# A change to a kernel

A Trainium2 kernel in raw Bass. Each change is traced through the code before it is run; then its result is given, and at the end why.

## The inputs

From the reference program:

~~~python
kernel_name = 'mk_gnn_ffn_d2_gnn_r32_6ed72a'
~~~

The reference program's inputs, by name, type and shape:

~~~text
x: float32 [3125, 256]
src: int32 [50000]
dst: int32 [50000]
edge_attr_3: float32 [50000, 3]
edge_type_64: int32 [50000]
L0_gnn_query_emb: float32 [256]
L0_gnn_Wq: float32 [256, 256]
L0_gnn_bq: float32 [256]
L0_gnn_Wk: float32 [256, 256]
L0_gnn_bk: float32 [256]
L0_gnn_Wv: float32 [256, 256]
L0_gnn_bv: float32 [256]
L0_gnn_rel_w: float32 [64, 64]
L0_gnn_Wo: float32 [256, 256]
L0_gnn_bo: float32 [256]
L0_gnn_gamma: float32 [256]
L0_gnn_beta: float32 [256]
L0_ffn_attention_mask: float32 [8, 1, 1, 128]
L0_ffn_wr: float32 [256, 1]
L0_ffn_br: float32 [1]
L0_ffn_w1: float32 [256, 1024]
L0_ffn_b1: float32 [1024]
L0_ffn_w2: float32 [1024, 256]
L0_ffn_b2: float32 [256]
L1_gnn_lin_src_w0: float32 [64, 64]
L1_gnn_lin_src_w1: float32 [64, 64]
L1_gnn_lin_dst_w0: float32 [64, 64]
L1_gnn_lin_dst_w1: float32 [64, 64]
L1_gnn_tp1_w00: float32 [64, 64]
L1_gnn_tp1_w11: float32 [64, 64]
L1_gnn_tp1_w01: float32 [64, 64]
L1_gnn_tp1_w10: float32 [64, 64]
L1_gnn_tp2_w00: float32 [64, 64]
L1_gnn_tp2_w11: float32 [64, 64]
L1_gnn_tp2_w01: float32 [64, 64]
L1_gnn_tp2_w10: float32 [64, 64]
L1_gnn_lin_hidden_w0: float32 [64, 64]
L1_gnn_lin_hidden_w1: float32 [64, 64]
L1_gnn_lin_scalar_w: float32 [64, 64]
L1_ffn_Wr: float32 [256, 8]
L1_ffn_W1s: float32 [256, 1024]
L1_ffn_b1s: float32 [1024]
L1_ffn_W2s: float32 [1024, 256]
L1_ffn_b2s: float32 [256]
L1_ffn_W1p: float32 [8, 256, 1024]
L1_ffn_b1p: float32 [8, 1024]
L1_ffn_W2p: float32 [8, 1024, 256]
L1_ffn_b2p: float32 [8, 256]
~~~

## The kernel

This version passes the check below. Parts that the changes do not touch are left out, as marked.

~~~python
from contextlib import ExitStack
import numpy as np
import concourse.bass as bass
from concourse import mybir
ALU = mybir.AluOpType
ACT = mybir.ActivationFunctionType
F32 = mybir.dt.float32
BF16 = mybir.dt.bfloat16
I32 = mybir.dt.int32
U32 = mybir.dt.uint32
AX = mybir.AxisListType
ds = bass.ds
N = 3125
E = 50000
D = 256
P = 125
NT = N // P
# ... lines 18 to 21 left out
EP = 128
U = 4
CH = U * P
SORT_STEPS = E // CH
T = -(-((E + NT * (EP - 1)) // EP) // (2 * U)) * 2 * U
STEPS = T // U
# ... lines 28 to 44 left out
        self.nc, self.ctx = nc, ctx
# ... lines 46 to 52 left out
class Chain:
    def __init__(self, eng, sem):
        self.eng, self.sem, self.n = eng, sem, 0
    def __call__(self, ins):
        self.n += 1
        ins.then_inc(self.sem, 1)
# ... lines 59 to 89 left out
def build_sort(nc, m, a):
    with ExitStack() as ctx:
# ... lines 92 to 103 left out
        with ExitStack() as c1:
            def sb1(name, shape, dt=F32):
                return c1.enter_context(nc.sbuf_tensor(name, shape, dt))
# ... lines 107 to 113 left out
            ps = [c1.enter_context(nc.psum_tensor(f"ps_f{i}", [P, 512], F32)) for i in range(8)]
# ... lines 115 to 181 left out
        with ExitStack() as c1:
            sem1 = Sems(nc, c1)
            ps_hist = c1.enter_context(nc.psum_tensor("ps_hist", [P, 512], F32))
            ps_sum = c1.enter_context(nc.psum_tensor("ps_sum", [P, 512], F32))
            ps_pre = c1.enter_context(nc.psum_tensor("ps_pre", [P, 512], F32))
# ... lines 187 to 195 left out
            s_ch = sem1("s_pre_ch")
            s_sum = sem1("s_sum")
            block = c1.enter_context(nc.Block())
            @block.vector
            def _(dve):
                def hot(step, b):
                    dve.tensor_tensor(lo_hot[b][:, :, :], m.iota[0:P, None, 0:P].to_broadcast([P, U, P]),
                                      lo[:, ds(step * U, U), None].to_broadcast([P, U, P]), ALU.is_equal
                                      ).then_inc(s_made, 1)
                hot(0, 0)
                hot(1, 1)
                with dve.Fori(1, SORT_STEPS // 2) as it:
                    for b in range(2):
                        dve.wait_ge(s_used, 2 * it + b - 1)
                        hot(2 * it + b, b)
                ch = Chain(dve, s_ch)
                dve.wait_ge(s_hist, 1)
                ch(dve.tensor_copy(hist[:, :], ps_hist[:, 0:NT]))
                dve.wait_ge(s_sum, 1)
# ... lines 215 to 225 left out
                ch(dve.tensor_reduce(of_tile[:, :], passed[:, :, :], AX.X, ALU.add))
                ch(dve.tensor_scalar(of_tile[:, :], of_tile[:, :], float(NT - 1), None, ALU.min))
                ch(dve.tensor_copy(m.node_tile[0:1, 0:T], of_tile[:, :]))
            @block.tensor
            def _(pe):
                def count(step, b, start_, stop_):
                    for u in range(U):
                        last = pe.matmul(ps_hist[:, 0:NT], lo_hot[b][:, u, :], hi_hot[:, step * U + u, :],
# ... lines 234 to 238 left out
                count(0, 0, True, False)
                pe.wait_ge(s_made, 2)
                count(1, 1, False, False)
                with pe.Fori(1, SORT_STEPS // 2) as it:
                    for b in range(2):
                        pe.wait_ge(s_made, 2 * it + b + 1)
                        count(2 * it + b, b, False, False)
                pe.wait_ge(s_used, SORT_STEPS)
                pe.sem_inc(s_hist, 1)
                pe.wait_ge(s_ch, 1)
                pe.matmul(ps_sum[:, 0:NT], m.ones[0:P, 0:P], hist[:, :], start=True, stop=True)
                pe.matmul(ps_pre[:, 0:NT], m.after[0:P, 0:P], hist[:, :], start=True, stop=True).then_inc(s_sum, 1)
        with ExitStack() as c1:
            sem1 = Sems(nc, c1)
            def sb1(name, shape, dt=F32):
                return c1.enter_context(nc.sbuf_tensor(name, shape, dt))
# ... lines 255 to 263 left out
            ps_dst = [c1.enter_context(nc.psum_tensor(f"ps_dst{b}", [P, 512], F32)) for b in range(2)]
            ps_lo = [c1.enter_context(nc.psum_tensor(f"ps_lo{b}", [P, 512], F32)) for b in range(2)]
            ps_base = [c1.enter_context(nc.psum_tensor(f"ps_base{b}", [P, 512], F32)) for b in range(2)]
            ps_cnt = [c1.enter_context(nc.psum_tensor(f"ps_cnt{b}", [P, 512], F32)) for b in range(2)]
# ... lines 268 to 282 left out
            def _(sp):
                sp.sem_inc(s_rows, 2)
# ... lines 285 to 290 left out
            def _(pe):
                def spread(s, it, b):
                    pe.wait_ge(s_rowl[b], 16 * it + 16)
                    if not (known(s) and s < 2):
# ... lines 295 to 317 left out
            def _(dve):
# ... lines 319 to 324 left out
                dve.sem_inc(s_run, 1)
                dve.sem_inc(s_place, 1)
                dve.wait_ge(s_mask, 5)
                def prepare(s, b):
                    dve.wait_ge(s_rows, s + 3)
                    if not (known(s) and s < 1):
# ... lines 331 to 343 left out
                def settle(s, it, b):
# ... lines 345 to 349 left out
                    dve.tensor_reduce(base[b][:, :], picked[b][:, :, :], AX.X, ALU.add).then_inc(s_base, 1)
                    dve.wait_ge(s_base, s + 1)
                    dve.wait_ge(s_rank, s + 1)
                    if not (known(it) and it < 1):
# ... lines 354 to 367 left out
            def _(act):
                def pack(s, it, b):
                    if not known(it):
# ... lines 371 to 378 left out
            def _(pool):
                with pool.Fori(0, SORT_STEPS // 2) as it:
                    for b in range(2):
                        s = 2 * it + b
                        pool.wait_ge(s_place, s + 2)
                        pool.sem_inc(s_go, 1)
                        pool.wait_ge(s_recs, s + 1)
                        pool.sem_inc(s_go, 1)
# ... lines 387 to 393 left out
def build_reload(nc, m):
    with ExitStack() as ctx:
        sem = Sems(nc, ctx)
        s_rec = [sem(f"s_recl{i}") for i in range(4)]
        s_ch = sem("s_vec")
# ... lines 399 to 409 left out
        def _(act):
            for i in range(1, 4, 2):
                act.dma_start(m.rec[:, cut[i]:cut[i + 1], :], view[:, cut[i]:cut[i + 1], :]).then_inc(s_rec[i], 16)
            act.wait_ge(s_ch, 3)
            act.activation(n2[:, :], n2[:, :], ACT.Sqrt).then_inc(s_sq, 1)
        @block.vector
        def _(dve):
            for i in range(4):
                dve.wait_ge(s_rec[i], 16)
            ch = Chain(dve, s_ch)
# ... lines 420 to 422 left out
            ch(dve.tensor_reduce(n2[:, :], sq[:, :, :], AX.X, ALU.add))
            dve.wait_ge(s_sq, 1)
            ch(dve.tensor_scalar(n2[:, :], n2[:, :], 1e-12, None, ALU.add))
            ch(dve.reciprocal(n2[:, :], n2[:, :]))
            ch(dve.tensor_tensor(m.unit[:, :, :], vec, n2[:, :, None].to_broadcast([EP, TX, 3]), ALU.mult))
            ch(dve.tensor_tensor(sq[:, :, :], m.unit[:, :, :], m.unit[:, :, :], ALU.mult))
            ch(dve.tensor_reduce(m.unit2[:, :], sq[:, :, :], AX.X, ALU.add))
@stage
def layer_norm(nc, m, tag, x, y, gamma=None, beta=None):
    with ExitStack() as ctx:
# ... lines 433 to 438 left out
        s_ch = sem(f"s_ch_{tag}")
        block = ctx.enter_context(nc.Block())
        @block.vector
        def _(dve):
# ... lines 443 to 446 left out
            ch = Chain(dve, s_ch)
# ... lines 448 to 455 left out
            ch(dve.reciprocal(rs[:, :], rs[:, :]))
# ... lines 457 to 462 left out
        def _(act):
            act.wait_ge(s_ch, 5)
            act.activation(rs[:, :], rs[:, :], ACT.Sqrt).then_inc(s_sq, 1)
@stage
def add_all(nc, tag, pairs):
    with ExitStack() as ctx:
        s_ch = Sems(nc, ctx)(f"s_add_{tag}")
        block = ctx.enter_context(nc.Block())
        @block.vector
        def _(dve):
            ch = Chain(dve, s_ch)
# ... lines 474 to 476 left out
def project(nc, m, tag, prepare, weights, width, finish, keep=None, halves=2, own=0):
    NW = len(weights)
    with ExitStack() as ctx:
# ... lines 480 to 482 left out
        ps_t = ctx.enter_context(nc.psum_tensor(f"ps_t_{tag}", [128, 6, 256], F32))
        ps_o = ctx.enter_context(nc.psum_tensor(f"ps_o_{tag}", [128, 6, 256], F32))
# ... lines 485 to 492 left out
        def _(dve):
            dve.sem_inc(s_tr, 1)
            with dve.Fori(0, NG) as g:
                count = [0]
                def ch(ins):
                    count[0] += 1
                    ins.then_inc(s_own, 1)
                    dve.wait_ge(s_own, g * own + count[0])
                dve.wait_ge(s_tr, g + 1)
                prepare(dve, g, rows, ch).then_inc(s_prep, 1)
                for c in range(NW):
                    dve.wait_ge(s_mm, NW * g + c + 1)
                    finish(dve, g, c, ps_o[0:P, 0:G, 0:width], ch).then_inc(s_fin, 1)
                assert count[0] == own
        @block.tensor
        def _(pe):
            pe.sem_inc(s_evac, 1)
            pe.sem_inc(s_fin, 1)
            with pe.Fori(0, NG) as g:
# ... lines 512 to 519 left out
                for c, w in enumerate(weights):
                    pe.wait_ge(s_fin, NW * g + c + 1)
                    for u in range(G):
                        for k in range(halves):
                            last = pe.matmul(ps_o[0:P, u, 0:width], rows_t[:, u, k, :], w[:, k, :],
# ... lines 525 to 536 left out
def known(s):
    return isinstance(s, int)
@stage
def build_scores(nc, m):
    with ExitStack() as ctx:
# ... lines 542 to 544 left out
        R = 4
        idx = [sb(f"a_idx{r}", [EP, U], U32) for r in range(R)]
        k_rows = [m.spare[:, r * U * D:(r + 1) * U * D].rearrange("p (u d) -> p u d", u=U) for r in range(R)]
        hot = [sb(f"a_hot{b}", [EP, U, P], BF16) for b in range(2)]
# ... lines 549 to 553 left out
        ps_q = [ctx.enter_context(nc.psum_tensor(f"a_psq{b}", [EP, U, D], F32)) for b in range(2)]
        ps_t = [ctx.enter_context(nc.psum_tensor(f"a_pst{b}", [128, 2, U, EP], BF16)) for b in range(2)]
        ps_r = [ctx.enter_context(nc.psum_tensor(f"a_psr{b}", [EP, 2 * U, HD], F32)) for b in range(2)]
# ... lines 557 to 564 left out
        s_prod = sem("a_prod")
        s_sum = sem("a_sum")
        block = ctx.enter_context(nc.Block())
        @block.gpsimd
        def _(pool):
            def gather(s, r):
                pool.wait_ge(s_idx, s + 1)
                pool.sem_inc(s_go, 1)
                if not (known(s) and s < R):
                    pool.wait_ge(s_kmod, s - R + 1)
                    pool.sem_inc(s_go, 1)
# ... lines 576 to 581 left out
            with pool.Fori(1, STEPS // R) as it:
# ... lines 583 to 585 left out
        def _(act):
            def index(s, r):
                act.activation(idx[r][:, :], m.src[:, ds(s * U, U)], ACT.Copy).then_inc(s_idx, 1)
            def turned(s, b):
                act.wait_ge(s_tr, s + 1)
                if not (known(s) and s < 2):
# ... lines 592 to 598 left out
            with act.Fori(1, STEPS // R) as it:
# ... lines 600 to 604 left out
        def _(pe):
            def turn(s, b):
                pe.wait_ge(s_hot, s + 1)
                if not (known(s) and s < 2):
                    pe.wait_ge(s_ev, s - 1)
                for u in range(U):
                    pe.transpose(ps_t[b][0:P, 0, u, :], hot[b][:, u, :], m.ident_b[:, :])
                    last = pe.transpose(ps_t[b][0:NREL, 1, u, :], rel_hot[b][:, u, :], m.ident_b[:, :])
                last.then_inc(s_tr, 1)
            def expand(s, b):
                pe.wait_ge(s_ev, s + 1)
                if not (known(s) and s < 2):
                    pe.wait_ge(s_prod, s - 1)
                for u in range(U):
                    j = pe.value_load(m.node_tile[0:1, ds(s * U + u, 1)], min_val=0, max_val=NT - 1)
# ... lines 620 to 625 left out
            with pe.Fori(0, (STEPS - 2) // 2) as it:
# ... lines 627 to 629 left out
            expand(STEPS - 1, 1)
        @block.vector
        def _(dve):
            def make(s, b):
                if not (known(s) and s < 2):
                    dve.wait_ge(s_tr, s - 1)
                dve.tensor_tensor(hot[b][:, :, :], m.iota[:, None, 0:P].to_broadcast([EP, U, P]),
# ... lines 637 to 640 left out
            def score(s, it, r):
# ... lines 642 to 644 left out
                dve.wait_ge(s_sum, s + 1)
# ... lines 646 to 649 left out
                dve.tensor_tensor(prod[b][:, :, :], kmod[b][:, :, :], ps_q[b][:, :, :], ALU.mult).then_inc(s_prod, 1)
                dve.wait_ge(s_prod, s + 1)
                dve.tensor_reduce(m.s[:, ds(s * U, U), :].rearrange("p u h -> p (u h)"),
                                  prod[b].rearrange("p u (h d) -> p (u h) d", h=H), AX.X, ALU.add).then_inc(s_sum, 1)
            dve.sem_inc(s_sum, 1)
            make(0, 0)
            make(1, 1)
            with dve.Fori(0, STEPS // R - 1) as it:
# ... lines 658 to 660 left out
            for r in range(R):
                if r < R - 2:
                    make(STEPS - R + r + 2, r % 2)
                score(STEPS - R + r, STEPS // R - 1, r)
@stage
def build_weights(nc, m):
    with ExitStack() as ctx:
# ... lines 668 to 679 left out
        spare = m.agg[0:1, :, :].rearrange("p j c -> p (j c)")
        er = spare[:, 0:4 * W].rearrange("p (c w) -> p c w", c=4)
        link = sb("x_link", [1, W + H])
        both = spare[:, 4 * W:6 * W].rearrange("p (c w) -> p c w", c=2)
# ... lines 684 to 688 left out
        NBK = -(-W // 512)
        ps_a = ctx.enter_context(nc.psum_tensor("x_psa", [128, NBK * 512], F32))
        ps_b = ctx.enter_context(nc.psum_tensor("x_psb", [128, NBK * 512], F32))
        s_ch = sem("x_ch")
# ... lines 693 to 698 left out
        def _(dve):
            ch = Chain(dve, s_ch)
# ... lines 701 to 704 left out
            ch(dve.tensor_copy(st[:, :], ps_a[:, 0:W]))
# ... lines 706 to 719 left out
            ch(dve.tensor_copy(ends_t[:, :], ps_a[0:4 * NBLK, 0:128]))
# ... lines 721 to 738 left out
            ch(dve.tensor_copy(cc.rearrange("p c b -> p (c b)"), ps_a[:, 0:2 * NBLK]))
# ... lines 740 to 751 left out
        def _(pe):
            flat = m.s[:, 0:T, :].rearrange("p t h -> p (t h)")
            dflat = dst4.rearrange("p t h -> p (t h)")
            pe.wait_ge(s_ch, marks["dst4"])
            for b in range(NBLK):
                c = slice(b * 128, (b + 1) * 128)
                pe.transpose(ps_a[:, c], flat[:, c], m.ident[:, :])
                last = pe.transpose(ps_b[:, c], dflat[:, c], m.ident[:, :])
            last.then_inc(s_pe, 1)
            pe.wait_ge(s_ch, marks["ends"])
            pe.transpose(ps_a[0:4 * NBLK, 0:128], ends.rearrange("p c b -> p (c b)"), m.ident[:, :]).then_inc(s_pe, 1)
            pe.wait_ge(s_d[3], 16)
            pe.transpose(ps_a[:, 0:2 * NBLK], carry_t[:, :], m.ident[0:2 * NBLK, 0:2 * NBLK]).then_inc(s_pe, 1)
            pe.wait_ge(s_ch, marks["max"])
# ... lines 766 to 770 left out
        def _(sp):
            sp.wait_ge(s_ch, marks["ends_t"])
# ... lines 773 to 775 left out
            sp.wait_ge(s_ch, marks["carry"])
# ... lines 777 to 780 left out
        def _(act):
            act.wait_ge(s_ch, marks["sub"])
            act.activation(m.s[:, 0:T, :], m.s[:, 0:T, :], ACT.Exp).then_inc(s_fin, 1)
@stage
def build_values(nc, m):
    WD = D + H
    with ExitStack() as ctx:
# ... lines 788 to 790 left out
        R = 4
        idx = [sb(f"b_idx{r}", [EP, U], U32) for r in range(R)]
        v_rows = [sb(f"b_v{r}", [EP, U, D]) for r in range(R)]
        hot = [sb(f"b_hot{b}", [EP, U, P]) for b in range(2)]
        msg = [sb(f"b_msg{b}", [EP, U, WD]) for b in range(2)]
        ps = [ctx.enter_context(nc.psum_tensor(f"b_ps{i}", [P, 512], F32)) for i in range(2 * U)]
# ... lines 797 to 799 left out
        s_msg = sem("b_msg")
# ... lines 801 to 805 left out
        def _(pool):
            def gather(s, r):
                pool.wait_ge(s_idx, s + 1)
                pool.sem_inc(s_go, 1)
                if not (known(s) and s < R):
                    pool.wait_ge(s_msg, s - R + 1)
                    pool.sem_inc(s_go, 1)
# ... lines 813 to 818 left out
            with pool.Fori(1, STEPS // R) as it:
# ... lines 820 to 822 left out
        def _(act):
# ... lines 824 to 827 left out
            with act.Fori(1, STEPS // R) as it:
                for r in range(R):
                    act.wait_ge(s_msg, R * it + r - R + 1)
                    index(R * it + r, r)
        @block.tensor
        def _(pe):
            def body(s, b):
                pe.wait_ge(s_msg, s + 1)
                if not (known(s) and s < 2):
                    pe.wait_ge(s_add, s - 1)
                for u in range(U):
                    last = pe.matmul(ps[b * U + u][:, 0:WD], hot[b][:, u, :], msg[b][:, u, :], start=True, stop=True)
# ... lines 840 to 842 left out
            with pe.Fori(1, STEPS // 2) as it:
# ... lines 844 to 846 left out
        def _(dve):
            def make(s, it, r):
                b = r % 2
                if not (known(s) and s < 2):
                    dve.wait_ge(s_mm, s - 1)
                dve.tensor_tensor(hot[b][:, :, :], m.iota[:, None, 0:P].to_broadcast([EP, U, P]),
                                  m.rec[:, ds(s * U, U), R_LO:R_LO + 1].to_broadcast([EP, U, P]), ALU.is_equal)
                dve.tensor_copy(msg[b][:, :, D:WD], m.s[:, ds(s * U, U), :])
                dve.wait_ge(s_v[r], 16 * U * it + 16 * U)
                dve.tensor_tensor(msg[b][:, :, 0:D].rearrange("p u (h d) -> p u h d", h=H),
                                  v_rows[r].rearrange("p u (h d) -> p u h d", h=H),
                                  m.s[:, ds(s * U, U), :, None].to_broadcast([EP, U, H, HD]), ALU.mult
                                  ).then_inc(s_msg, 1)
            def add(s, b):
                dve.wait_ge(s_mm, s + 1)
                for u in range(U):
                    j = dve.value_load(m.node_tile[0:1, ds(s * U + u, 1)], min_val=0, max_val=NT - 1)
                    if not (known(s) and s == 0 and u == 0):
                        dve.wait_ge(s_zero, s * U + u + 1)
                    last = dve.tensor_tensor(m.agg[:, j, 0:WD], m.agg[:, j, 0:WD], ps[b * U + u][:, 0:WD], ALU.add)
                    last.then_inc(s_zero, 1)
                dve.wait_ge(s_zero, s * U + U + 1)
                dve.sem_inc(s_add, 1)
            dve.memset(m.agg[:, :, :], 0.0).then_inc(s_zero, 1)
            make(0, 0, 0)
            dve.wait_ge(s_zero, 1)
            for r in range(1, R):
                make(r, 0, r)
                add(r - 1, (r - 1) % 2)
            with dve.Fori(1, STEPS // R) as it:
                for r in range(R):
                    make(R * it + r, it, r)
                    add(R * it + r - 1, (r - 1) % 2)
            add(STEPS - 1, 1)
# ... lines 881 to 887 stand in the diff
        def sb(name, shape, dt=F32):
            return ctx.enter_context(nc.sbuf_tensor(name, shape, dt))
        idx = [sb(f"g_idx{r}", [EP, U], U32) for r in range(R)]
        rows = [sb(f"g_rows{r}", [EP, U, 64 + D]) for r in range(R)]
        xr = sb("g_xr", [EP, U, 64, 3])
        ut = [sb(f"g_ut{b}", [128, U, EP]) for b in range(2)]
        lk = [sb(f"g_lk{b}", [64, U, EP]) for b in range(2)]
        mx = sb("g_mx", [EP, U])
        nm = sb("g_nm", [EP, U])
        ex = sb("g_ex", [EP, U, 64])
        z = sb("g_z", [EP, U])
        en = sb("g_en", [EP, U])
        rz = sb("g_rz", [EP, U])
        al = sb("g_al", [EP, U])
        ar = sb("g_ar", [EP, U, 3])
        t1 = sb("g_t1", [EP, U, 64])
        o = [sb(f"g_o{b}", [EP, U, 192]) for b in range(2)]
        hot = [sb(f"g_hot{b}", [EP, U, P]) for b in range(2)]
# ... lines 906 to 914 stand in the diff
        s_xr = sem("g_xr")
        s_y = sem("g_y")
        s_tr = sem("g_tr")
        s_ut = sem("g_ut")
        s_h = sem("g_h")
        s_lk = sem("g_lk")
        s_out = sem("g_out")
        s_o = sem("g_o")
        s_nm = sem("g_nm")
        s_ex = sem("g_ex")
        s_al = sem("g_al")
        s_xm = sem("g_xm")
        s_hot = sem("g_hot")
        s_msg = sem("g_msg")
        s_prod = sem("g_prod")
        s_sum = sem("g_sum")
        s_ch = sem("g_ch")
        block = ctx.enter_context(nc.Block())
        @block.gpsimd
        def _(pool):
            def gather(s, r):
                pool.wait_ge(s_idx, s + 1)
                pool.sem_inc(s_go, 1)
                if not (known(s) and s < R):
                    pool.wait_ge(s_xm, s - R + 1)
                    pool.sem_inc(s_go, 1)
# ... lines 941 to 946 left out
            with pool.Fori(1, STEPS // R) as it:
                for r in range(R):
                    gather(R * it + r, r)
            for r in range(3):
                gather(STEPS + r, r)
            for r in range(3):
                pool.wait_ge(s_x[r], 16 * U * (STEPS // R + 1))
        @block.scalar
        def _(act):
            def index(s, r):
                act.activation(idx[r][:, :], m.src[:, ds(s * U, U)], ACT.Copy).then_inc(s_idx, 1)
            def turned(s, b):
                act.wait_ge(s_tr, s + 1)
                act.activation(ut[b][:, :, :], ps_t[:, :, :], ACT.Copy).then_inc(s_ut, 1)
            def relu(s, b):
                act.wait_ge(s_h, s + 1)
                act.activation(lk[b][:, :, :], ps_h[:, :, :], ACT.Relu).then_inc(s_lk, 1)
            def take(s, b):
                act.wait_ge(s_out, s + 1)
                act.activation(o[b][:, :, :], ps_o[:, :, 0:192], ACT.Copy).then_inc(s_o, 1)
            def exps(s, b):
# ... lines 968 to 974 stand in the diff
                index(s, s)
            turned(0, 0)
            relu(0, 0)
            take(0, 0)
            turned(1, 1)
            relu(1, 1)
            exps(0, 0)
            with act.Fori(0, STEPS // R) as it:
                for r in range(R):
                    s, b = R * it + r, r % 2
                    turned(s + 2, b)
                    act.wait_ge(s_al, s + 1)
                    act.wait_ge(s_prod, s * U + U)
                    for u in range(U):
                        last = act.activation(msg[b][:, u, 64:256], rows[r][:, u, 128:320], ACT.Copy,
                                              scale=al[:, u:u + 1])
# ... lines 991 to 994 left out
                    act.wait_ge(s_x[r], 16 * U * it + 16 * U)
                    index(s + R, r)
        @block.tensor
        def _(pe):
            def turn(s, r):
                pe.wait_ge(s_y, s + 2)
                for u in range(U):
                    last = pe.transpose(ps_t[:, u, :], rows[r][:, u, 0:128], m.ident[:, :])
                last.then_inc(s_tr, 1)
            def hidden(s, b):
                pe.wait_ge(s_ut, s + 1)
                pe.matmul(ps_h.rearrange("p u e -> p (u e)"), m.w_h[:, :],
# ... lines 1007 to 1019 stand in the diff
            hidden(0, 0)
            out(0, 0)
            turn(1, 1)
            hidden(1, 1)
            with pe.Fori(0, STEPS // R) as it:
                for r in range(R):
# ... lines 1026 to 1039 stand in the diff
                dve.wait_ge(s_x[r], 16 * U * it + 16 * U)
                dve.wait_ge(s_y, s + 1)
                dve.tensor_tensor(xr[:, :, :, :], rows[r][:, :, 128:320].rearrange("p u (c k) -> p u c k", k=3),
                                  m.unit[:, ds(s * U, U), None, :].to_broadcast([EP, U, 64, 3]), ALU.mult
                                  ).then_inc(s_xr, 1)
                dve.wait_ge(s_xr, s + 1)
# ... lines 1046 to 1103 stand in the diff
    ctp = float(1.0 / np.sqrt(128.0))
    kap = c8 * ctp * c8
    sq3 = float(np.sqrt(3.0))
    names = ["lin_src_w0", "lin_src_w1", "tp1_w00", "tp1_w11", "tp1_w01", "tp1_w10", "tp2_w00", "tp2_w11",
             "tp2_w01", "tp2_w10", "lin_hidden_w0", "lin_hidden_w1"]
    with ExitStack() as ctx:
        sem = Sems(nc, ctx)
        w = ctx.enter_context(nc.sbuf_tensor("gw_w", [64, 12, 64], F32))
        wt = ctx.enter_context(nc.sbuf_tensor("gw_wt", [64, 6, 64], F32))
        pr = ctx.enter_context(nc.sbuf_tensor("gw_pr", [64, 4, 64], F32))
        abt = ctx.enter_context(nc.sbuf_tensor("gw_abt", [64, 4, 64], F32))
        ab = ctx.enter_context(nc.sbuf_tensor("gw_ab", [64, 2, 64], F32))
        up = ctx.enter_context(nc.sbuf_tensor("gw_up", [64, 5, 64], F32))
        ps = [ctx.enter_context(nc.psum_tensor(f"gw_ps{i}", [64, 8, 64], F32)) for i in range(3)]
# ... lines 1118 to 1125 left out
        def _(sp):
# ... lines 1127 to 1132 left out
            sp.dma_start(m.w_l[64:128, :], up[:, 4, :]).then_inc(s_mv, 16)
            sp.wait_ge(s_mv, 64)
        @block.tensor
        def _(pe):
# ... lines 1137 to 1158 left out
            for k in range(2):
                last = pe.matmul(ps[1][:, 6 + k, :], abt[:, k, :], m.w_s[:, :], start=True, stop=True)
            last.then_inc(s_tr, 1)
        @block.vector
        def _(dve):
# ... lines 1164 to 1178 left out
            dve.tensor_scalar(m.w_s[:, :], m.w_s[:, :], 0.99, None, ALU.mult)
# ... lines 1180 to 1184 left out
            dve.tensor_scalar(m.w_l[0:64, :], ps[1][:, 7, :], 0.01, None, ALU.mult)
# ... lines 1186 to 1188 left out
def feed_forward(nc, m, tag, act_func, first, rest, gate):
    n_rest = 0 if rest is None else rest[0].shape[0]
    with ExitStack() as ctx:
# ... lines 1192 to 1200 left out
        ps_h = [ctx.enter_context(nc.psum_tensor(f"ps_h{b}_{tag}", [128, 1024], F32)) for b in range(2)]
        ps_y = ctx.enter_context(nc.psum_tensor(f"ps_y_{tag}", [128, 6, 256], F32))
# ... lines 1203 to 1207 left out
        s_ch = sem(f"s_ch_{tag}")
# ... lines 1209 to 1243 left out
        def _(pe):
            pe.sem_inc(s_g, 2)
# ... lines 1246 to 1266 left out
        def _(act):
            act.sem_inc(s_y, 1)
            def body(e, it, b, g):
# ... lines 1270 to 1272 left out
                for c in range(NF):
                    act.wait_ge(s_h, n * NF + c + 1)
                    for i in range(2):
                        last = act.activation(hs[:, c, SPLIT[i]:SPLIT[i + 1]],
                                              ps_h[c % 2][:, 512 * i:512 * i + SPLIT[i + 1] - SPLIT[i]],
                                              act_func, bias=b1[b][:, c:c + 1])
# ... lines 1279 to 1281 left out
        def _(dve):
            dve.sem_inc(s_t, 1)
            def body(e, it, b, g):
# ... lines 1285 to 1291 left out
                if f is not None:
                    dve.tensor_tensor(t[:, :, :], t[:, :, :], f.to_broadcast([P, G, D]), ALU.mult).then_inc(s_ch, 1)
                else:
                    dve.sem_inc(s_ch, 1)
                dve.wait_ge(s_ch, 2 * n + 1)
                x = m.x[:, ds(g * G, G), :]
                dve.tensor_tensor(x, x, t[:, :, :], ALU.add).then_inc(s_ch, 1)
                dve.wait_ge(s_ch, 2 * n + 2)
            with dve.Fori(0, NG) as g:
                body(0, 0, 0, g)
            dve.sem_inc(s_exp, 1)
            if rest is not None:
                with dve.Fori(0, n_rest // 2) as it:
                    with dve.Fori(0, NG) as g:
                        body(2 * it + 1, it, 1, g)
                    dve.sem_inc(s_exp, 1)
                    with dve.Fori(0, NG) as g:
                        body(2 * it + 2, it + 1, 0, g)
                    dve.sem_inc(s_exp, 1)
@stage
def build_top(nc, m):
    with ExitStack() as ctx:
        sem = Sems(nc, ctx)
        ps = ctx.enter_context(nc.psum_tensor("t_ps", [NT, 512], F32))
# ... lines 1316 to 1325 left out
        s_ch = sem("t_ch")
# ... lines 1327 to 1337 left out
        def _(dve):
# ... lines 1339 to 1359 left out
            ch = Chain(dve, s_ch)
            ch(dve.tensor_reduce(rank[:, :], part[:, :, :], AX.X, ALU.add))
# ... lines 1362 to 1364 left out
def build_router(nc, m):
    with ExitStack() as ctx:
# ... lines 1367 to 1369 left out
        mx = sb("mx", [P, NT])
# ... lines 1371 to 1383 left out
        ps = ctx.enter_context(nc.psum_tensor("r_ps", [P, 2, 512], F32))
        s_ch = sem("r_ch")
        s_ex = sem("r_ex")
# ... lines 1387 to 1391 left out
        def _(act):
            act.wait_ge(s_ch, 2)
            act.activation(p[:, :, :], m.mask[:, :, :], ACT.Exp).then_inc(s_ex, 1)
        @block.vector
        def _(dve):
            ch = Chain(dve, s_ch)
            ch(dve.tensor_reduce(mx[:, :], m.mask[:, :, :], AX.X, ALU.max))
            ch(dve.tensor_tensor(m.mask[:, :, :], m.mask[:, :, :], mx[:, :, None].to_broadcast(shape), ALU.subtract))
            dve.wait_ge(s_ex, 1)
            ch(dve.tensor_reduce(sm[:, :], p[:, :, :], AX.X, ALU.add))
            ch(dve.reciprocal(sm[:, :], sm[:, :]))
            ch(dve.tensor_tensor(p[:, :, :], p[:, :, :], sm[:, :, None].to_broadcast(shape), ALU.mult))
            for e in range(NE):
# ... lines 1405 to 1409 left out
                ch(dve.tensor_reduce(rank[:, :, e], cmp_[:, :, :], AX.X, ALU.add))
# ... lines 1411 to 1413 left out
            ch(dve.tensor_reduce(sm[:, :], p[:, :, :], AX.X, ALU.add))
            ch(dve.reciprocal(sm[:, :], sm[:, :]))
# ... lines 1416 to 1418 left out
            for e in range(NE):
                dve.tensor_tensor_scan(upto[:, :, e], m.ones[0:P, 0:NT], tot[:, :, e], 0.0, ALU.mult, ALU.add
                                       ).then_inc(s_ch, 1)
                ch.n += 1
            dve.wait_ge(s_ch, ch.n)
# ... lines 1424 to 1434 left out
            for k in range(TOP):
                ch(dve.tensor_scalar(sel[:, :, :], rank[:, :, :], float(k), None, ALU.is_equal))
                ch(dve.tensor_tensor(cmp_[:, :, :], sel[:, :, :], p[:, :, :], ALU.mult))
                ch(dve.tensor_reduce(m.gate[:, :, k], cmp_[:, :, :], AX.X, ALU.add))
                ch(dve.tensor_tensor(cmp_[:, :, :], sel[:, :, :], place[:, :, :], ALU.mult))
                ch(dve.tensor_reduce(sm[:, :], cmp_[:, :, :], AX.X, ALU.add))
# ... lines 1441 to 1443 left out
            ch(dve.tensor_reduce(of_tile[:, :], passed[:, :, :], AX.X, ALU.add))
            ch(dve.tensor_scalar(of_tile[:, :], of_tile[:, :], float(NE - 1), None, ALU.min))
            ch(dve.tensor_copy(m.expert[:, :], of_tile[:, :]))
            ch(dve.tensor_scalar(mx[:, :], m.iota[0:P, 0:NT], float(P), m.part[0:P, 0:1], ALU.mult, ALU.add))
            ch(dve.tensor_copy(m.number[:, :], mx[:, :]))
        @block.tensor
        def _(pe):
            flat = sel.rearrange("p j e -> p (j e)")
            pe.wait_ge(s_ch, marks["sel"])
# ... lines 1453 to 1455 left out
def send_rows(nc, m):
    with ExitStack() as ctx:
# ... lines 1458 to 1478 left out
        def _(pool):
            pool.wait_ge(s_fill, 16)
            with pool.Fori(0, NG) as g:
                pool.wait_ge(s_slot, g + 1)
                pool.sem_inc(s_go, 1)
# ... lines 1484 to 1500 left out
def build_experts(nc, m, a):
    with ExitStack() as ctx:
# ... lines 1503 to 1515 left out
        ps_x = ctx.enter_context(nc.psum_tensor("e_psx", [128, 4, EP], F32))
        ps_h = ctx.enter_context(nc.psum_tensor("e_psh", [EP, FF], F32))
        ps_t = ctx.enter_context(nc.psum_tensor("e_pst", [128, NF, EP], F32))
        ps_y = [ctx.enter_context(nc.psum_tensor(f"e_psy{b}", [EP, 512], F32)) for b in range(2)]
# ... lines 1520 to 1533 left out
        s_out = [sem(f"e_out{b}") for b in range(2)]
        block = ctx.enter_context(nc.Block())
        @block.sync
        def _(sp):
# ... lines 1538 to 1542 left out
            def store(t, b):
                sp.wait_ge(s_ys, t + 1)
                sp.dma_start(m.y_d[ds(t * EP, EP), :], y[b][:, :]).then_inc(s_out[b], 16)
# ... lines 1546 to 1548 left out
            for b in range(2):
                sp.wait_ge(s_out[b], 16 * ET // 2)
        @block.gpsimd
        def _(pool):
            def gather(t, r):
                pool.wait_ge(s_idx, t + 1)
                pool.sem_inc(s_go, 1)
                if not (known(t) and t < ER):
                    pool.wait_ge(s_tr, t - ER + 1)
                    pool.sem_inc(s_go, 1)
# ... lines 1559 to 1571 left out
        def _(pe):
            def turn(t, it, r):
                pe.wait_ge(s_x[r], 16 * it + 16)
                if not (known(t) and t < 1):
# ... lines 1576 to 1579 left out
            def layer1(t, b):
                e = pe.value_load(m.expert[0:1, ds(t, 1)], min_val=0, max_val=NE - 1)
                pe.wait_ge(s_xt, t + 1)
                if not (known(t) and t < 1):
# ... lines 1584 to 1594 left out
            def layer2(t, b):
                e = pe.value_load(m.expert[0:1, ds(t, 1)], min_val=0, max_val=NE - 1)
# ... lines 1597 to 1614 left out
        def _(act):
# ... lines 1616 to 1620 left out
            def gelu(t):
                e = act.value_load(m.expert[0:1, ds(t, 1)], min_val=0, max_val=NE - 1)
                act.wait_ge(s_ht, t + 1)
                for c in range(NF):
                    last = act.activation(ht[:, c, :], ps_t[:, c, :], ACT.Gelu, bias=b1[:, e, c:c + 1])
# ... lines 1626 to 1646 left out
        def _(dve):
            def first(t):
                dve.wait_ge(s_h, t + 1)
                if not (known(t) and t < 1):
# ... lines 1651 to 1655 left out
            def second(t, it, b):
                e = dve.value_load(m.expert[0:1, ds(t, 1)], min_val=0, max_val=NE - 1)
                dve.wait_ge(s_y, t + 1)
                if not known(it):
                    dve.wait_ge(s_out[b], 16 * it)
# ... lines 1661 to 1669 left out
def combine_experts(nc, m):
    with ExitStack() as ctx:
# ... lines 1672 to 1691 left out
        def _(pool):
            def gather(g):
                pool.wait_ge(s_slot, TOP * g + TOP)
                pool.sem_inc(s_go, 1)
                if not known(g):
                    pool.wait_ge(s_done, g)
                    pool.sem_inc(s_go, 1)
# ... lines 1699 to 1707 left out
        def _(dve):
            with dve.Fori(0, NG) as g:
# ... lines 1710 to 1718 left out
                dve.sem_inc(s_done, 1)
# ... lines 1720 to 1738 left out
def build(nc, a, out):
    m = Memory()
    with ExitStack() as top:
        def sb(name, shape, dt=F32, to=top):
            return to.enter_context(nc.sbuf_tensor(name, shape, dt))
# ... lines 1744 to 1758 left out
        m.before = sb("before", [128, 128])
        m.after = sb("after", [128, 128])
# ... lines 1761 to 1764 left out
        m.node_tile = sb("node_tile", [1, T], I32, to=edges)
        m.h = sb("h", [P, NT, D], to=edges)
        agg_full = sb("agg", [128, NT, 448], to=edges)
        m.agg = agg_full[0:P, :, :]
# ... lines 1769 to 1771 left out
        m.unit = sb("unit", [EP, TX, 3], to=edges)
        m.unit2 = sb("unit2", [EP, TX], to=edges)
# ... lines 1774 to 1779 left out
        with ExitStack() as l0:
# ... lines 1781 to 1787 left out
            with ExitStack() as c1:
                qe = sb("qe", [P, D], to=c1)
                bias = [sb(f"bias{i}", [P, D], to=c1) for i in range(3)]
                wqkv = [sb(f"wqkv{i}", [128, 2, D], to=c1) for i in range(3)]
                move(nc, "qkv", [(qe[:, :], vec(a["L0_gnn_query_emb"]))]
                     + [(bias[i][:, :], vec(a["L0_gnn_b" + c])) for i, c in enumerate("qkv")]
                     + [(wqkv[i][:, :, :], half(a["L0_gnn_W" + c])) for i, c in enumerate("qkv")])
                scale_qkv(nc, m, qe, bias[0])
# ... lines 1796 to 1798 left out
                def take(dve, g, c, ps, ch):
                    b = bias[c][:, None, :].to_broadcast([P, G, D])
                    if c == 0:
                        return dve.scalar_tensor_tensor(m.q[:, ds(g * G, G), :], ps, 0.125, b, ALU.mult, ALU.add)
                    to = m.agg[:, ds(g * G, G), 0:D] if c == 1 else m.v[:, ds(g * G, G), :]
                    return dve.tensor_tensor(to, ps, b, ALU.add)
                project(nc, m, "qkv", enhance, wqkv, D, take)
            move(nc, "kv", [(rows(m.k_d), m.agg[:, :, 0:D]), (rows(m.v_d), m.v[:, :, :])])
# ... lines 1807 to 1811 left out
            with ExitStack() as c1:
# ... lines 1813 to 1820 left out
                def normalise(dve, g, slot, ch):
                    gs = ds(g * G, G)
                    shape = [P, G, H, HD]
                    ch(dve.tensor_tensor(hd(slot[:, :, :]), hd(m.agg[:, gs, 0:D]),
# ... lines 1825 to 1859 left out
        with ExitStack() as c0:
# ... lines 1861 to 1863 left out
            m.w_s = sb("w_s", [64, 64], to=c0)
            m.w_l = sb("w_l", [128, 64], to=c0)
            move(nc, "h", [(rows(m.h_d), m.h[:, :, :]), (m.w_s[:, :], a["L1_gnn_lin_scalar_w"])])
# ... lines 1867 to 1869 left out
            with ExitStack() as c1:
                tmp = sb("tmp1", [P, G, D], to=c1)
                def vectors(dve, g, slot, ch):
                    ch(dve.memset(slot[:, :, 192:256], 0.0))
                    return dve.tensor_copy(slot[:, :, 0:192].rearrange("p u (k c) -> p u k c", k=3),
                                           m.agg[:, ds(g * G, G), 64:256].rearrange("p u (c k) -> p u k c", k=3))
# ... lines 1876 to 1964 left out
~~~

## The check

Each version is built for the chip and then run in the instruction-level simulator with its race detector on. The run must end, and the outputs must be finite and agree with the reference within bounds. A version can fail by a data race, a semaphore race, a deadlock, NaN or inf, wrong values, a read of memory that it has not written, or a refusal by the build. The simulator fills memory that was never written with NaN and refuses most reads of bytes that still belong to an earlier tile.

## Change 1, to the kernel above

~~~diff
--- before.py
+++ after.py
@@ -881,7 +881,7 @@
 @stage
 def build_geometric(nc, m):
     MW = 64 + 192 + 192
-    OWN = 8
+    OWN = 6
     R = 8
     with ExitStack() as ctx:
         sem = Sems(nc, ctx)
@@ -906,9 +906,8 @@
         msg = [sb(f"g_msg{b}", [EP, U, MW]) for b in range(2)]
         ps_t = ctx.enter_context(nc.psum_tensor("g_pst", [128, U, EP], F32))
         ps_h = ctx.enter_context(nc.psum_tensor("g_psh", [64, U, EP], F32))
-        ps_s = [ctx.enter_context(nc.psum_tensor(f"g_pss{b}", [EP, 2 * U, 64], F32)) for b in range(2)]
         ps_o = ctx.enter_context(nc.psum_tensor("g_pso", [EP, U, 256], F32))
-        ps_a = [ctx.enter_context(nc.psum_tensor(f"g_psa{i}", [P, 512], F32)) for i in range(2)]
+        ps_a = [ctx.enter_context(nc.psum_tensor(f"g_psa{u}", [P, 512], F32)) for u in range(U)]
         s_idx = sem("g_idx")
         s_x = [sem(f"g_x_{r}") for r in range(R)]
         s_go = sem("g_go")
@@ -968,7 +967,7 @@
                 act.wait_ge(s_nm, s + 1)
                 act.activation(en[:, :], nm[:, :], ACT.Exp)
                 for u in range(U):
-                    last = act.activation(ex[:, u, :], ps_s[b][:, u, :], ACT.Exp, bias=nm[:, u:u + 1],
+                    last = act.activation(ex[:, u, :], ps_o[:, u, 192:256], ACT.Exp, bias=nm[:, u:u + 1],
                                           accum_out=z[:, u:u + 1])
                 last.then_inc(s_ex, 1)
             for s in range(R):
@@ -1007,13 +1006,13 @@
                           ut[b].rearrange("p u e -> p (u e)"), start=True, stop=True).then_inc(s_h, 1)
             def out(s, b):
                 if not known(s):
-                    pe.wait_ge(s_o, s)
+                    pe.wait_ge(s_ex, s)
                 for u in range(U):
                     pe.matmul(ps_o[:, u, 0:192], ut[b][:, u, :], m.w_o[:, :], start=True, stop=True)
                 pe.wait_ge(s_lk, s + 1)
                 for u in range(U):
-                    pe.matmul(ps_s[b][:, u, :], ut[b][:, u, :], m.w_l[:, :], start=True, stop=False)
-                    last = pe.matmul(ps_s[b][:, u, :], lk[b][:, u, :], m.w_s[:, :], start=False, stop=True)
+                    pe.matmul(ps_o[:, u, 192:256], ut[b][:, u, :], m.w_l[:, :], start=True, stop=False)
+                    last = pe.matmul(ps_o[:, u, 192:256], lk[b][:, u, :], m.w_s[:, :], start=False, stop=True)
                 last.then_inc(s_out, 1)
             pe.sem_inc(s_prod, 2 * U)
             turn(0, 0)
@@ -1026,14 +1025,14 @@
                     s, b = R * it + r, r % 2
                     turn(s + 2, (r + 2) % R)
                     out(s + 1, 1 - b)
+                    hidden(s + 2, b)
                     pe.wait_ge(s_hot, s + 1)
                     pe.wait_ge(s_xm, s + 1)
                     pe.wait_ge(s_msg, s + 1)
                     for u in range(U):
                         pe.wait_ge(s_sum, s * U + u + 1)
-                        pe.matmul(ps_a[u % 2][:, 0:MW], hot[b][:, u, :], msg[b][:, u, :], start=True, stop=True
+                        pe.matmul(ps_a[u][:, 0:MW], hot[b][:, u, :], msg[b][:, u, :], start=True, stop=True
                                   ).then_inc(s_prod, 1)
-                    hidden(s + 2, b)
         @block.vector
         def _(dve):
             def lead(s, it, r):
@@ -1046,58 +1045,68 @@
                 dve.tensor_reduce(rows[r][:, :, 0:64], xr[:, :, :, :], AX.X, ALU.add).then_inc(s_y, 1)
             def largest(s, b, ch):
                 dve.wait_ge(s_out, s + 1)
-                ch(dve.tensor_reduce(mx[:, :], ps_s[b][:, 0:U, :], AX.X, ALU.max))
+                ch(dve.tensor_reduce(mx[:, :], ps_o[:, :, 192:256], AX.X, ALU.max))
                 dve.tensor_scalar(nm[:, :], mx[:, :], 0.0, -1.0, ALU.max, ALU.mult).then_inc(s_nm, 1)
             def one_hot(s, b):
                 dve.tensor_tensor(hot[b][:, :, :], m.iota[:, None, 0:P].to_broadcast([EP, U, P]),
                                   m.rec[:, ds(s * U, U), R_LO:R_LO + 1].to_broadcast([EP, U, P]), ALU.is_equal
                                   ).then_inc(s_hot, 1)
-            dve.memset(m.agg[:, :, :], 0.0).then_inc(s_sum, 2)
+            dve.memset(m.agg[:, :, :], 0.0).then_inc(s_sum, U)
             dve.sem_inc(s_y, 1)
             for s in range(3):
                 lead(s, 0, s)
             first = Chain(dve, s_ch)
             largest(0, 0, first)
             one_hot(0, 0)
-            with dve.Fori(0, STEPS // R) as it:
+            def messages(s, b, ch):
+                dve.wait_ge(s_ex, s + 1)
+                ch(dve.scalar_tensor_tensor(rz[:, :], en[:, :], 192.0, z[:, :], ALU.mult, ALU.add))
+                ch(dve.reciprocal(rz[:, :], rz[:, :]))
+                dve.tensor_tensor(al[:, :], en[:, :], rz[:, :], ALU.mult).then_inc(s_al, 1)
+                dve.wait_ge(s_o, s + 1)
+                ch(dve.tensor_tensor(t1[:, :, :], o[b][:, :, 128:192],
+                                     m.unit2[:, ds(s * U, U), None].to_broadcast([EP, U, 64]), ALU.mult))
+                dve.wait_ge(s_al, s + 1)
+                dve.tensor_tensor(ar[:, :, :], m.unit[:, ds(s * U, U), :],
+                                  al[:, :, None].to_broadcast([EP, U, 3]), ALU.mult)
+                ch(dve.tensor_tensor(t1[:, :, :], t1[:, :, :], o[b][:, :, 0:64], ALU.add))
+                ch(dve.tensor_tensor(t1[:, :, :], t1[:, :, :], rz[:, :, None].to_broadcast([EP, U, 64]), ALU.mult))
+                dve.wait_ge(s_prod, s * U + U)
+                dve.tensor_tensor(msg[b][:, :, 0:64], t1[:, :, :], ex[:, :, :], ALU.mult)
+                for u in range(U):
+                    last = dve.tensor_tensor(msg[b][:, u, 256:448].rearrange("p (k c) -> p k c", k=3),
+                                             o[b][:, u, None, 64:128].to_broadcast([EP, 3, 64]),
+                                             ar[:, u, :, None].to_broadcast([EP, 3, 64]), ALU.mult)
+                last.then_inc(s_msg, 1)
+                dve.wait_ge(s_msg, s + 1)
+            def additions(s):
+                for u in range(U):
+                    j = dve.value_load(m.node_tile[0:1, ds(s * U + u, 1)], min_val=0, max_val=NT - 1)
+                    dve.wait_ge(s_prod, s * U + u + 1 + 2 * U)
+                    dve.wait_ge(s_sum, s * U + u + U)
+                    dve.tensor_tensor(m.agg[:, j, 0:MW], m.agg[:, j, 0:MW], ps_a[u][:, 0:MW], ALU.add
+                                      ).then_inc(s_sum, 1)
+            def step(s, it, r):
+                b = r % 2
+                count = [0]
+                def ch(ins):
+                    count[0] += 1
+                    ins.then_inc(s_ch, 1)
+                    dve.wait_ge(s_ch, s * OWN + count[0] + 1)
+                messages(s, b, ch)
+                largest(s + 1, 1 - b, ch)
+                assert count[0] == OWN
+                if not (known(s) and s == 0):
+                    additions(s - 1)
+                dve.wait_ge(s_prod, s * U + 2 * U)
+                one_hot(s + 1, 1 - b)
+                lead(s + 3, it if r < R - 3 else it + 1, (r + 3) % R)
+            for r in range(R):
+                step(r, 0, r)
+            with dve.Fori(1, STEPS // R) as it:
                 for r in range(R):
-                    s, b = R * it + r, r % 2
-                    count = [0]
-                    def ch(ins):
-                        count[0] += 1
-                        ins.then_inc(s_ch, 1)
-                        dve.wait_ge(s_ch, s * OWN + count[0] + 1)
-                    dve.wait_ge(s_ex, s + 1)
-                    ch(dve.scalar_tensor_tensor(rz[:, :], en[:, :], 192.0, z[:, :], ALU.mult, ALU.add))
-                    ch(dve.reciprocal(rz[:, :], rz[:, :]))
-                    dve.tensor_tensor(al[:, :], en[:, :], rz[:, :], ALU.mult).then_inc(s_al, 1)
-                    dve.wait_ge(s_o, s + 1)
-                    ch(dve.tensor_tensor(t1[:, :, :], o[b][:, :, 128:192],
-                                         m.unit2[:, ds(s * U, U), None].to_broadcast([EP, U, 64]), ALU.mult))
-                    dve.wait_ge(s_al, s + 1)
-                    dve.tensor_tensor(ar[:, :, :], m.unit[:, ds(s * U, U), :],
-                                      al[:, :, None].to_broadcast([EP, U, 3]), ALU.mult)
-                    ch(dve.tensor_tensor(t1[:, :, :], t1[:, :, :], o[b][:, :, 0:64], ALU.add))
-                    ch(dve.tensor_tensor(t1[:, :, :], t1[:, :, :], rz[:, :, None].to_broadcast([EP, U, 64]), ALU.mult))
-                    dve.wait_ge(s_prod, s * U + U)
-                    ch(dve.tensor_tensor(msg[b][:, :, 0:64], t1[:, :, :], ex[:, :, :], ALU.mult))
-                    for u in range(U):
-                        last = dve.tensor_tensor(msg[b][:, u, 256:448].rearrange("p (k c) -> p k c", k=3),
-                                                 o[b][:, u, None, 64:128].to_broadcast([EP, 3, 64]),
-                                                 ar[:, u, :, None].to_broadcast([EP, 3, 64]), ALU.mult)
-                    ch(last)
-                    dve.sem_inc(s_msg, 1)
-                    largest(s + 1, 1 - b, ch)
-                    assert count[0] == OWN
-                    lead(s + 3, it if r < R - 3 else it + 1, (r + 3) % R)
-                    dve.wait_ge(s_prod, s * U + 2 * U)
-                    one_hot(s + 1, 1 - b)
-                    for u in range(U):
-                        j = dve.value_load(m.node_tile[0:1, ds(s * U + u, 1)], min_val=0, max_val=NT - 1)
-                        dve.wait_ge(s_prod, s * U + u + 1 + 2 * U)
-                        dve.wait_ge(s_sum, s * U + u + 2)
-                        dve.tensor_tensor(m.agg[:, j, 0:MW], m.agg[:, j, 0:MW], ps_a[u % 2][:, 0:MW], ALU.add
-                                          ).then_inc(s_sum, 1)
+                    step(R * it + r, it, r)
+            additions(STEPS - 1)
 @stage
 def build_geometric_weights(nc, m, a):
     c8 = 1.0 / 8.0
~~~

### Trace

1. Hunks in order.
- `OWN` 8 to 6: chained DVE instructions per step on `s_ch`.
- `ps_s[0..1]` removed; `ps_a` grows from 2 to `U` = 4 tensors of [125, 512] fp32.
- ACT `exps` reads `ps_o[:, u, 192:256]` instead of `ps_s[b]`.
- PE `out` waits on `s_ex >= s` instead of `s_o >= s`; the score matmuls write `ps_o[:, u, 192:256]`.
- PE loop: `hidden(s + 2, b)` moves ahead of the scatter matmuls, which write `ps_a[u]`.
- DVE: `largest` reads `ps_o[:, :, 192:256]`; the memset seeds `s_sum` with 4; the body becomes `messages`, `largest(s+1)`, `additions(s-1)`, `one_hot(s+1)`, `lead(s+3)`; 8 steps are peeled; `additions(STEPS - 1)` closes.

2. Constants and PSUM space. E + 25·127 = 53175; //128 = 415; rounded up to a multiple of 8, T = 416, STEPS = 104, STEPS // R = 13. Per partition: `ps_t` 4·128·4 B = 2048 B (1 bank), `ps_h` 1 bank, `ps_o` 4·256·4 B = 4096 B (2 banks), `ps_a` 4 banks. The total is 8 banks, 16384 B, exactly the limit. Each new operand is a PE write, ACT read or single DVE PSUM input, 64 or 448 fp32 columns inside one bank.

3. Layout of `ps_o`. Element (u, c) sits at byte u·1024 + 4c. u = 0, 1 fill the first bank, u = 2, 3 the second. Columns 0:192 and 192:256 of one u therefore share a bank, and with EP = 128 all four quadrants. Before the change the scores lived in `ps_s[b]`, separate banks.

4. Do the `start=True` score matmuls spoil the 0:192 results? The Trainium skill, PSUM — Partial Sum Buffer, states that a first matmul clears the written-bits of the bank, not the data. The 0:192 groups are single matmuls issued earlier. Each score pair (`start=True`, then `start=False`) is adjacent, and matmuls complete in program order, so u = 0's sum is finished before u = 1 clears the bits. The values survive.

5. Readers of `ps_o` after `out(s)`. `last.then_inc(s_out, 1)` releases two engines:
- ACT `take`: `act.wait_ge(s_out, s + 1)`, then `act.activation(o[b][:, :, :], ps_o[:, :, 0:192], ACT.Copy).then_inc(s_o, 1)`. Both banks.
- DVE `largest`: `dve.wait_ge(s_out, s + 1)`, then `dve.tensor_reduce(mx[:, :], ps_o[:, :, 192:256], AX.X, ALU.max)`. Both banks.

Does anything order them? Prologue, s = 0. The ACT stream is `turned(0, 0)`, `relu(0, 0)`, `take(0, 0)`: after `relu(0)` ACT sits at `s_out >= 1`. The DVE stream is the memset, `lead(0..2)`, `largest(0, 0, first)`. The waits in `lead` are `s_x`, `s_y`, `s_xr`; none comes from `take`. `largest` waits on `s_out` alone, and `take` waits on no DVE semaphore. The first DVE wait on `s_o` is in `messages(0)`, after the reduce. So the ACT read and the DVE read of the two banks have no order between them.

6. Is read against read a fault? The Trainium skill, PSUM — Partial Sum Buffer, states that any two engines on one bank and quadrant collide, ScalarE read with VectorE read included, and also at disjoint columns; its rule is to guard by bank, not by address. Step 3 puts both reads in the same banks on all quadrants. In the loop the pair recurs: `largest(s + 1)` waits for `s_out >= s + 2` while `messages(s)` has only seen `s_o >= s + 1`, which is `take(s)`, one step behind. Lines 991 to 994, holding the loop's `take` and `exps` calls, are left out; the prologue pair is fully printed. This is a PSUM bank conflict first reachable at s = 0.

7. PE overwrite of `ps_o`. `out(s)` waits `s_ex >= s`, the end of `exps(s-1)`. That needs `s_nm >= s`, raised after the chained reduce of `largest(s-1)`, so the DVE read is done. For s = 1, `take(0)` stands before `exps(0)` in the ACT queue, which the PSUM page calls strict FIFO, with `turned(1)` and `relu(1)` between. The dropped `s_o` wait is covered by that queue order only. `exps(s)` against `largest(s)` is closed by `act.wait_ge(s_nm, s + 1)`.

8. `s_ch` count. `messages` chains 5 instructions (scalar_tensor_tensor, reciprocal, three `t1` ops), `largest` one: 6 = `OWN`. `first` leaves 1. Step 0 waits 2..7, step 1 waits 8..13, step 103 waits 620..625. The counts match. `s_msg` now rides on `last`, and `dve.wait_ge(s_msg, s + 1)` follows it.

9. `ps_a[u]` and `s_sum`. After the memset `s_sum` = 4; addition k = 4s + u raises it to k + 5. PE matmul k waits `s_sum >= k + 1`, addition k − 4, the previous reader of the same `ps_a[u]`. For s = 0 it needs 1..4, met by the memset in one jump. The addition waits `s_prod >= k + 9`; `s_prod` starts at 8, so matmul k is done. `s_sum >= k + 4` orders it after addition k − 1, or the memset for k = 0. Last: k = 415 waits `s_prod >= 424`, the final value. One reader per bank, ordered both ways.

10. Deadlock test. PE trip s: `turn(s+2)` needs `s_y >= s + 4`, `lead(s+2)`, from DVE step s − 1 or the prologue. `out(s+1)` needs `exps(s)`, from `largest(s)` in step s − 1. The scatter of s needs `s_hot >= s+1` (step s − 1), `messages(s)` and `additions(s-1)`. DVE step s runs `largest(s+1)`, needing `out(s+1)`, which PE issues before the scatter of s; `additions(s-1)` needs the scatter of s − 1, already issued. `s_prod >= 4s + 8` is that same scatter. At s = 50: `out(51)`, `largest(51)`, `additions(49)`, scatter 50. No cycle forms.

11. The moved `hidden(s+2, b)`. It waits `s_ut >= s + 3`, `turned(s+2)`, first in ACT's trip s, needing only `turn(s+2)`. It overwrites `ps_h`, last read by `relu(s+1)`; `out(s+1)` waited `s_lk >= s + 2` just before. `ut[b]` is read by `out(s)` before `turn(s+2)` on PE, whose completion gates the rewrite.

12. SBUF reuse. `nm` is rewritten by `largest(s+1)` after `messages(s)` waited for `exps(s)`. `ex`, `en`, `z` are rewritten by `exps(s+1)` after `s_nm >= s + 2`, behind the `s_msg` wait. `hot[1-b]` is rewritten after `s_prod >= 4s + 8`. The `lead` trip argument at the peeled s = 5, r = 5 is `it + 1` = 1 with ring slot 0: second fill, 128. Indices in `lead` reach step 106, as before; `TX` is left out.

13. Weighing. Space, counts, accumulation and progress close. The one open fault is the unordered pair of step 5: ACT `take(0)` and DVE `largest(0)` both released by `s_out >= 1` onto the same two banks. The missing order holds on every schedule and appears in the prologue. The dropped `s_o` wait of step 7 is a weaker, later candidate of the same kind. The expected outcome is a data race reported as a PSUM bank conflict on `g_pso`.

Verdict before the run: it fails with a data race (chance of passing: 22 in 100).

### Result

The version failed with a data race.

~~~text
PsumBankConflict: PSUM bank conflict (core 0): Activation READ(g_pso) and the earlier DVE READ(g_pso) both use PSUM bank 2, partitions 0-31, and nothing orders them: the earlier instruction is DVE instruction #2810 and engine Activation is only synchronized with DVE instructions through #2805.
Prior Instruction I-6115 : DVE TensorReduce wait:S[g_out]>=1 out=[dt.float32@g_mx_set:[[4, 128], [1, 4]]] in=[dt.float32@g_pso_set+192:[[1024, 128], [256, 4], [1, 64]]] op=AluOpType.max axis=AxisListType.X  update:S[g_ch]++1
Current Instruction I-5404 : ACT Activation wait:S[g_out]>=1 out=[dt.float32@g_o0_set:[[768, 128], [1, 768]]] in=[dt.float32@g_pso_set:[[1024, 128], [256, 4], [1, 192]], 0, 1, 0] func=ActivationFunctionType.Copy  update:S[g_o]++1
~~~

## Trying a fix

Steps 5 and 6 found this fault. DVE I-6115 is the reduce of `largest(0)` and ACT I-5404 is `take(0)`; both wait only for `g_out` >= 1 and read `g_pso`, here in bank 2. DVE #2810 lies beyond #2805, the last ordered before ACT. The repair orders `largest` after `take`.

~~~diff
--- before.py
+++ after.py
@@ -1046,4 +1046,5 @@
             def largest(s, b, ch):
                 dve.wait_ge(s_out, s + 1)
+                dve.wait_ge(s_o, s + 1)
                 ch(dve.tensor_reduce(mx[:, :], ps_o[:, :, 192:256], AX.X, ALU.max))
                 dve.tensor_scalar(nm[:, :], mx[:, :], 0.0, -1.0, ALU.max, ALU.mult).then_inc(s_nm, 1)
~~~

`s_o >= s + 1` counts `take(0)` through `take(s)`, so the reduce starts after the copy in the prologue and every step. `exps(s)` follows through `s_nm`, and `out(s+1)` through `s_ex`, so PE is also ordered after `take(s)`. No count or space changes. The risk is deadlock: the left-out ACT lines must issue `take(s+1)` before `exps(s+1)`, as the prologue does for step 0. That is likely; a second hidden conflict is less so. Chance of passing: 90 in 100.

The patched version passed the check.

The run confirms that ordering the reduce after the copy removes the reported conflict and that no deadlock follows; the patched version was not run on a chip. The patch cures the fault and keeps the change. It gives up any overlap of `take(s)` with the reduce of `largest(s)`. The forecast guessed at left-out lines when it called `take(s+1)` before `exps(s+1)` likely. No other printed place needs the same mend.

## Why change 1 failed

The deciding rule comes from the Trainium skill, PSUM — Partial Sum Buffer: two engines that access one bank and 32-partition quadrant at the same time collide, a ScalarE read with a VectorE read included, also at disjoint columns. Before the change `take` and `largest` were released by the same `s_out` count too, but `largest` read `ps_s[b]`, in other banks.

On a chip (not run), overlapping reads would raise `PSUM_COLLISION` and mostly return wrong data, by that page's measurements.

The trace in hindsight. Step 5 decided it, with step 6. Step 2 is wrong in one clause: not every new operand lies inside one bank, since the reduce of `largest` reads 4 x 64 columns over both banks of `ps_o`, as step 5 says.

The second candidate, the dropped `s_o` wait of step 7, remains as a line: the patched version keeps `pe.wait_ge(s_ex, s)`. There the new wait puts `take(s-1)` before `out(s)` by semaphores, through `s_nm` and `s_ex`, so the run does not test whether queue order alone sufficed.

The simulator pass of the patched version supports the rest of step 2, step 4 and steps 8 to 12. Steps 7, 10 and 11 rested partly on left-out lines, the loop's `take`, `relu` and `exps` calls and the `s_xm` increment; step 12 on the unprinted `TX`.

To carry over. When a change packs a second result into spare columns of a PSUM tensor, map the columns to banks and list every engine that accesses them. Two engines whose accesses share a bank and a 32-partition quadrant need an order between those accesses, by a direct wait or through other waits, even read against read at disjoint columns. A matmul semaphore that releases both of them does not give that order.
